# A change to a kernel

A Trainium2 kernel in raw Bass. Each change is traced through the code before it is run; then its result is given, and at the end why.

## The inputs

From the reference program:

~~~python
kernel_name = 'mk_conv_preact_d2_conv_nchw256_r2_dc9fe8'
~~~

The reference program's inputs, by name, type and shape:

~~~text
x: float32 [2, 128, 128, 128]
L0_conv_Wa: float32 [128, 128]
L0_conv_ba: float32 [128]
L0_conv_Wb: float32 [128, 128]
L0_conv_bb: float32 [128]
L0_conv_Wg: float32 [128, 128]
L0_conv_bg: float32 [128]
L0_conv_Wo: float32 [128, 128]
L0_conv_bo: float32 [128]
L1_conv_w_off: float32 [18, 128, 3, 3]
L1_conv_b_off: float32 [18]
L1_conv_w_def: float32 [128, 128, 3, 3]
~~~

## The kernel

This version passes the check below. Parts that the changes do not touch are left out, as marked.

~~~python
from contextlib import ExitStack
import concourse.bass as bass
from concourse import mybir
IMGS, CH, HH, WW = 2, 128, 128, 128
P = 128
GC = 4
GROUPS = IMGS * CH // GC
GPI = CH // GC
FG = GC * WW
TAPS, NOFF = 9, 18
REACH = 2
MARGIN = REACH + 1
BR, WC = 4, 6
BPI = HH // BR
BANDS = IMGS * BPI
WINDOWS = -(-WW // WC)
LASTC = WW - (WINDOWS - 1) * WC
SRC_R, SRC_C = BR + 2 * MARGIN, WC + 2 * MARGIN
NEAR_C = WC + 2 * REACH
# ... lines 20 to 25 stand in the diff
BELOW_ALL = -1e30
EPS = 1e-5
TINY = 1e-30
# ... lines 29 to 33 left out
F16 = mybir.dt.float16
# ... lines 35 to 38 left out
RAW_AT = 96
CONST_AT = RAW_AT + NOFF
SUM_ROWS = CONST_AT + 3
TROWS = 3
# ... lines 43 to 45 left out
BAND_STEPS, ROW_STEPS = 12, 2 + 4 * TAPS
# ... lines 47 to 50 left out
AXIS_ROWS = 32
OWN = 3 * TAPS
PIXEL_SCALE, WEIGHT_TOP = 128.0, 8192.0
DEF, OFF = 0, 1
def wait(eng, sem, n):
    if isinstance(n, int) and n <= 0:
        return
    eng.wait_ge(sem, n)
def over(eng, first, last, end, step, body):
    for n in range(first):
        body(n, n % step)
    count = (end - first - last) // step * step
    with eng.Fori(0, count // step) as i:
        for u in range(step):
            body(i * step + (first + u), (first + u) % step)
    for n in range(first + count, end):
        body(n, n % step)
def preact_conv_kernel(nc, x, Wa, ba, Wb, bb, Wg, bg, Wo, bo, w_off, b_off, w_def,
                       ident_d, group_mask_d, select_d, select_all_d, coords_d, out):
    with ExitStack() as ctx:
        def sb(name, shape, dt=F32):
# ... lines 72 to 78 stand in the diff
        bank = [pairs[0][:, 0], pairs[0][:, 1], pairs[1][:, 0], pairs[1][:, 1]]
        bank += [ctx.enter_context(nc.psum_tensor(f"bank{i}", [P, 512], F32))[:]
                 for i in range(4, 8)]
        XR, BATCH = 8, 4
# ... lines 83 to 89 left out
        w_abg_hi, w_abg_lo = (sb(n, [P, 3, P], F16) for n in ("w_abg_hi", "w_abg_lo"))
# ... lines 91 to 94 left out
        xT_hi, xT_lo = (sb(n, [P, FG], F16) for n in ("xT_hi", "xT_lo"))
# ... lines 96 to 98 left out
        bias_off = sb("bias_off", [P, 1])
        w_hi, w_lo = (sb(n, [P, TAPS, P], F16) for n in ("w_hi", "w_lo"))
        woff_hi, woff_lo = (sb(n, [P, TAPS, 32], F16) for n in ("woff_hi", "woff_lo"))
# ... lines 102 to 108 stand in the diff
        weights = sb("weights", [P, 2, TAPS, BW])
        xg = (weights[:, 1].rearrange("p k c -> p (k c)")[:, 0:XR * FG]
              .rearrange("p (s c) -> p s c", s=XR))
# ... lines 112 to 117 left out
        z = sb("z", [P, 2, PADC, SRC_R])
# ... lines 119 to 123 left out
        x1g = (hy_flat[:, 0:BATCH * GC * PADC]
               .rearrange("p (s f w) -> p s f w", s=BATCH, f=GC))
        pad_rows = hx_flat[:, 0:MARGIN * PADC]
# ... lines 127 to 131 left out
        devs2 = sb("devs2", [P, GROUPS])
        vare2 = sb("vare2", [P, GROUPS])
        picked = sb("picked", [P, 2, IMGS, GPI])
# ... lines 135 to 144 stand in the diff
        zT = sb("zT", [P, 2, WINDOWS, P])
        w_defs = zT[:, 0, 0:TAPS, :]
        zT_flat = zT[:, 1].rearrange("p w c -> p (w c)")
# ... lines 148 to 162 left out
        res = x_bo
# ... lines 164 to 168 left out
        norm_now = sb("norm_now", [P, 2])
# ... lines 170 to 188 left out
        pad_out = sem("pad_out")
# ... lines 190 to 215 left out
        x1_ready = sem("x1_ready")
        bn2_done = sem("bn2_done")
# ... lines 218 to 232 stand in the diff
        hat_out = [sem(f"hat_out{s}") for s in range(2)]
        hat_in = [sem(f"hat_in{g}") for g in range(TROWS)]
# ... lines 235 to 245 left out
        y_ready = sem("y_ready")
        y_out = [sem(f"y_out{s}") for s in range(2)]
# ... lines 248 to 252 left out
        g_raw_in, g_row_in, g_res_in, g_y_out = (sem(f"g_{n}") for n in ("raw_in", "row_in",
# ... lines 254 to 256 left out
        g_step, g_z_ready, g_coords_ready, g_row_ready, g_zT_ready = (
            sem(f"g_{n}") for n in ("step", "z_ready", "coords_ready", "row_ready", "zT_ready"))
        g_weights_ready, g_added, g_y_ready = (
            sem(f"g_{n}") for n in ("weights_ready", "added", "y_ready"))
        def after_wait(eng):
            eng.sem_inc(waits_taken, 1)
        def general(eng, band, per_band, at_start=None, before_image=None, before_band=None):
            eng.wait_ge(flags_ready, 2)
            needed = eng.value_load(any_flag[:], min_val=0, max_val=1)
            with eng.If(needed != 0):
                if at_start:
                    at_start()
                with eng.Fori(0, IMGS) as img:
                    if before_image:
                        before_image()
                    with eng.Fori(0, BPI) as b:
# ... lines 273 to 278 left out
                        with eng.Else():
                            for semaphore, count in per_band:
                                eng.sem_inc(semaphore, count)
# ... lines 282 to 291 left out
        B_T, B_A, B_B, B_G, B_AB, B_O, B_ST, B_W = range(8)
        B_OFF, B_CONV, B_ZT, B_S = 2, 3, (4, 5), (6, 7)
# ... lines 294 to 298 left out
        def sampled_pair(b):
            return bank[B_S[b]][:, 0:TAPS * 2 * WC * BR].rearrange("p (k c) -> p k c", k=TAPS)
        ORDER = [(step[0], int(step[1:])) for step in (
# ... lines 302 to 318 stand in the diff
            def load_x(g, s):
                wait(sp, x_turned, g - XR + 1)
                wait(sp, xbo_ready, g - XR + 1)
                sp.dma_start(xg[:, s, :].rearrange("p (f w) -> p f w", f=GC),
                             x_groups[bass.ds(g, 1)].rearrange("g h f w -> (g h) f w")
# ... lines 324 to 326 left out
            for dst, src in ((w_abg[:, 0], Wa), (w_abg[:, 1], Wb), (w_abg[:, 2], Wg), (w_o[:], Wo),
# ... lines 328 to 332 left out
                sp.dma_start(dst, src).then_inc(in_f32, 16)
# ... lines 334 to 343 left out
            sp.dma_start(ramps[CONST_AT:SUM_ROWS, :], coords_d[0:3]).then_inc(in_select, 16)
            for axis, size in enumerate((SRC_R, SRC_C)):
# ... lines 346 to 348 left out
                for g in range(TROWS):
                    at = g * TROWS * size
                    sp.dma_start(
                        chosen[CONST_AT:CONST_AT + 1, axis, at:at + TROWS * size]
                        .rearrange("p (o k) -> p o k", k=TROWS),
                        select_d[axis * AXIS_ROWS + OWN:axis * AXIS_ROWS + OWN + 1]
                        .rearrange("p (k g) (c r) -> p g c r k", g=TROWS, r=SRC_R)
                        [:, g, 0:(1, SRC_C)[axis], 0:(SRC_R, 1)[axis], :]
                        .rearrange("p c r k -> p (c r) k"),
                        allow_slow_non_contiguous=True).then_inc(in_select, 16)
            sp.wait_ge(pad_set, 1)
            for b in range(IMGS):
# ... lines 361 to 366 stand in the diff
                             .rearrange("g r f w -> (g r) f w"),
                             x1g[:, s % BATCH]).then_inc(x1_out[s % BATCH], 16)
            def group(g, s):
                if isinstance(g, int) and g == 5:
                    sp.wait_ge(select_set, SELECT_STEPS - 1)
                    sp.dma_start(chosen[RAW_AT:RAW_AT + NOFF], chosen[0:NOFF]
                                 ).then_inc(in_select, 16)
                if not isinstance(g, int) or g + XR < GROUPS:
                    load_x(g + XR, s)
                if not isinstance(g, int) or g > 0:
                    store_x1(g - 1, (s - 1) % XR)
            over(sp, XR, XR, GROUPS, XR, group)
# ... lines 379 to 396 stand in the diff
                             .rearrange("b c q -> (b c) q"), y[:, s, :]).then_inc(y_out[s], 16)
            def spread_hats(n, s):
                sp.wait_ge(hat_out[s], landed(n, s, 32))
                for g in range(TROWS):
                    wait(sp, weights_ready, TAPS * (n - 1) + TROWS * (g + 1))
                    rows = [hat_rows[0][s, g].rearrange("(o r) c -> o r c", o=1),
                            hat_rows[1][s, g, g:g + NEAR_C].rearrange("(r o) c -> r o c", o=1)]
                    for dst, src in zip((hy_flat, hx_flat), rows):
                        sp.dma_start(dst[g * SRC_R:(g + NEAR_C) * SRC_R,
# ... lines 406 to 429 stand in the diff
                sp.dma_start(w_defs, w_def).then_inc(g_w_in, 16)
# ... lines 431 to 437 stand in the diff
                                    MARGIN:MARGIN + WW]
                             .rearrange("b c r w -> (b c) r w")).then_inc(g_res_in, 16)
                with sp.Fori(0, HH) as h:
                    sp.wait_ge(g_row_ready, n * HH + h + 1)
                    sp.dma_start(row_in, x1_pad[bass.ds(img, 1), :, bass.ds(h + MARGIN, 1),
                                                   MARGIN:MARGIN + WW]
                                 .rearrange("b c r w -> (b c) (r w)")).then_inc(g_row_in, 16)
                sp.wait_ge(g_y_ready, n + 1)
                sp.dma_start(out_v[bass.ds(img, 1), :, bass.ds(b * BW, BW)]
# ... lines 447 to 452 left out
        def _(pe):
# ... lines 454 to 469 left out
            def turn(g, s):
# ... lines 471 to 475 left out
                for f in range(GC):
                    mm = nc.tensor.transpose(bank[B_T][:, f * P:(f + 1) * P],
                                             xg[:, s, f * WW:(f + 1) * WW], ident[:])
                mm.then_inc(x_turned, 1)
            def gate(g):
                wait(pe, gated_ready, g + 1)
                wait(pe, x1_ready, g)
                for f in range(GC):
                    mm = nc.tensor.matmul(bank[B_O][:, f * P:(f + 1) * P],
                                          gated[:, f * P:(f + 1) * P], w_o[:],
                                          start=True, stop=True)
                mm.then_inc(o_done, 1)
# ... lines 488 to 491 left out
            for j in range(3):
                mm = nc.tensor.transpose(bank[B_W][0:1, j * P:(j + 1) * P], abg_most[:, j:j + 1],
                                         ident[:])
            mm.then_inc(abg, 1)
# ... lines 496 to 500 left out
            def group(g, s):
                known = isinstance(g, int)
# ... lines 503 to 516 left out
                for f in range(GC):
                    columns = slice(f * P, (f + 1) * P)
                    for i, (part, w) in enumerate(((xT_hi, w_abg_hi), (xT_hi, w_abg_lo),
                                                   (xT_lo, w_abg_hi))):
                        mm = nc.tensor.matmul(bank[B_B][:, columns], part[:, columns], w[:, 1],
                                              start=(i == 0), stop=(i == 2))
                mm.then_inc(b_done, 1)
                nc.tensor.matmul(bank[B_G], w_abg_hi[:, 2], xT_lo[:], start=False,
                                 stop=True).then_inc(g_done, 1)
                ahead = batch_ahead(g, s)
# ... lines 527 to 535 left out
                for f in range(GC):
                    mm = nc.tensor.matmul(bank[B_AB][:, f * P:(f + 1) * P],
                                          bm[:, f * P:(f + 1) * P], aT[:, f * P:(f + 1) * P],
                                          start=True, stop=True)
                mm.then_inc(ab_done, 1)
                if known and g == 4:
                    pe.wait_ge(scaling, 4)
                    for j in (DEF, OFF):
                        mm = nc.tensor.transpose(bank[B_W][0:1, j * P:(j + 1) * P],
                                                 w_most[:, j:j + 1], ident[:])
                    mm.then_inc(scaling, 1)
# ... lines 547 to 559 left out
            def conv(n, u, k):
                if k == 0:
                    wait(pe, lows_ready, PAIRS * (n + 1))
                    wait(pe, y_ready, n)
                for w_part, part in ((w_hi, samples_hi), (w_lo, samples_hi), (w_hi, samples_lo)):
                    mm = nc.tensor.matmul(bank[B_CONV], w_part[:, k, :], part[:, u, k, :],
                                          start=(k == 0 and (w_part, part) == (w_hi, samples_hi)),
                                          stop=(k == TAPS - 1 and part is samples_lo))
# ... lines 568 to 580 stand in the diff
                if p == 0:
                    wait(pe, weights_ready, TAPS * (n + 1))
                    a, v = zT_copied(n, TGROUPS - 1)
# ... lines 584 to 586 left out
                for w in (2 * p, 2 * p + 1):
                    cols = min(WC, WW - w * WC)
                    at = (w % 2) * BR * WC
                    mm = nc.tensor.matmul(
                        sampled_pair(b)[:, :, at:at + BR * cols],
# ... lines 592 to 594 left out
                mm.then_inc(sampled, 1)
            def turn_windows(n, u, g):
                if g == 0:
                    wait(pe, z_ready, n + 1)
# ... lines 599 to 605 left out
                for w in ws:
                    mm = nc.tensor.transpose(
# ... lines 608 to 610 left out
                mm.then_inc(z_turned, 1)
            def convolve_offsets(u):
                q = 4
                for k in range(TAPS):
                    ky, kx = k // 3, k % 3
                    at = 32 * (k % q)
                    mm = nc.tensor.matmul(
# ... lines 618 to 623 left out
            def convolve_offset_parts():
# ... lines 625 to 627 left out
                for i, (w, pixels, k) in enumerate(products):
                    ky, kx = k // 3, k % 3
                    at = 32 * (i % q)
                    mm = nc.tensor.matmul(
# ... lines 632 to 635 left out
            def offsets(n, u, _):
                wait(pe, z_lo_ready, n + 1)
                wait(pe, off_evicted, n)
# ... lines 639 to 654 left out
            nc.tensor.transpose(bank[B_OFF][0:1, 0:BANDS], far_band[:],
                                ident[0:BANDS, 0:BANDS]).then_inc(far_step, 1)
            def far_band_products(img, b, n):
# ... lines 658 to 662 left out
                with pe.Fori(0, HH) as h:
# ... lines 664 to 667 left out
                    for k in range(TAPS):
                        for d in range(2):
                            mm = nc.tensor.matmul(pairs[0][:, d, :],
                                                  select_all[0:KROWS, 2 * k + d, :],
                                                  parts[0:KROWS, :], start=True, stop=True)
                        mm.then_inc(g_coord_done, 1)
# ... lines 674 to 679 left out
                for k in range(TAPS):
                    mm = nc.tensor.matmul(bank[B_CONV], w_defs[:, k, :], samples[:, k, :],
                                          start=(k == 0), stop=(k == TAPS - 1))
                mm.then_inc(g_conv_done, 1)
# ... lines 684 to 689 left out
        def _(act):
            act.wait_ge(in_f32, 160)
            def norm_x(g, s):
# ... lines 693 to 698 left out
                nc.scalar.activation(xT[:], bank[B_T], ACT.Identity,
                                     bias=nbias[:, s // BATCH, s % BATCH:s % BATCH + 1],
                                     scale=rstd[:, s // BATCH, s % BATCH:s % BATCH + 1]
# ... lines 702 to 708 left out
            def group(g, s):
                ahead = not isinstance(g, int) or g + 1 < GROUPS
                if ahead:
# ... lines 712 to 714 left out
                nc.scalar.activation(aT[:], bank[B_A], ACT.Identity, bias=bias_a[:],
                                     scale=abg_unscale[:, 0:1]).then_inc(aT_ready, 1)
                if ahead:
                    high_x(g + 1)
                act.wait_ge(g_done, g + 1)
                wait(act, gated_ready, g)
                nc.scalar.activation(gT[:], bank[B_G], ACT.Sigmoid, bias=bias_g[:],
# ... lines 722 to 737 stand in the diff
                act.wait_ge(z_ready, n + 1)
                wait(act, off_done, n)
                nc.scalar.activation(z_hi[:], z[:, u, MARGIN - 1:MARGIN + 1 + WW,
                                                MARGIN - 1:MARGIN + 1 + BR],
# ... lines 742 to 748 stand in the diff
                                     ).then_inc(off_evicted, 1)
            def distances(n, u, _):
                act.wait_ge(located, n + 1)
                wait(act, hats_ready, n)
                wait(act, reached, n)
                nc.scalar.activation(dist[:], pairs[0][:], ACT.Abs).then_inc(dist_ready, 1)
            def store_hats(n, u, _):
                wait(act, hats_ready, n + 1)
                for axis, rows in enumerate((Y_ROWS, X_ROWS)):
                    act.dma_start(hat_rows[axis][u].rearrange("g r (k c) -> (g r k) c", k=TROWS),
                                  hats[0:rows, axis, :]).then_inc(hat_out[u], 16)
            def copy_samples(n, u, p):
# ... lines 761 to 765 left out
                nc.scalar.activation(samples_hi[:, u, :, c0:c1], sampled_pair(b)[:, :, 0:c1 - c0],
                                     ACT.Copy, scale=PIXEL_SCALE).then_inc(samples_ready, 1)
            def copy_windows(n, u, g):
# ... lines 769 to 797 left out
        def _(dve):
# ... lines 799 to 809 left out
            def deviations(c, s):
# ... lines 811 to 814 left out
                nc.vector.tensor_tensor(dev[:, s], mv[:, s, :, 0], mg[:, s, :, 0],
                                        ALU.subtract).then_inc(dev_ready, 1)
                dve.wait_ge(dev_ready, c + 1)
                nc.vector.tensor_tensor(dev2[:, s], dev[:, s], dev[:, s],
                                        ALU.mult).then_inc(dev2_ready, 1)
            def variance(c, s):
                dve.wait_ge(var_summed, c + 1)
                nc.vector.scalar_tensor_tensor(
                    out=spread[:, s], in0=bank[B_ST][:, 2 * BATCH:3 * BATCH], scalar=EPS,
                    in1=mg[:, s, :, 1], op0=ALU.add, op1=ALU.add).then_inc(spread_ready, 1)
                dve.wait_ge(spread_ready, c + 1)
                nc.vector.tensor_scalar(vare[:, s], spread[:, s], PIXEL_SCALE ** -2, None,
                                        ALU.mult).then_inc(vare_ready, 1)
            def norm_bias(c, s):
                dve.wait_ge(rstd_ready, c + 1)
                nc.vector.scalar_tensor_tensor(
                    out=nbias[:, s], in0=mg[:, s, :, 0], scalar=-1.0,
                    in1=rstd[:, s], op0=ALU.mult, op1=ALU.mult).then_inc(nb_ready, 1)
            def add_x(g, s):
# ... lines 834 to 841 left out
                nc.vector.tensor_tensor(
                    h, bank[B_O].rearrange("p (f w) -> p f w", f=GC),
                    x_bo[:, s % 2, :].rearrange("p (f w) -> p f w", f=GC),
                    ALU.add).then_inc(x1_ready, 1)
# ... lines 846 to 855 left out
            def scale_abg():
# ... lines 857 to 881 left out
                nc.vector.tensor_tensor(w_abg_lo[:], w_abg_work[:], w_abg_hi[:],
                                        ALU.subtract).then_inc(abg, 1)
            def scale_weights(g):
                if g == 2:
                    dve.wait_ge(in_def, 32)
                    dve.wait_ge(in_off, IN_OFF)
                    for j in (DEF, OFF):
                        nc.vector.scalar_tensor_tensor(
                            out=w_work[j], in0=w_flat[j], scalar=-1.0, in1=w_flat[j],
                            op0=ALU.mult, op1=ALU.max).then_inc(scaling, 1)
# ... lines 892 to 896 left out
                elif g == 4:
                    dve.wait_ge(select_set, 2)
                    for axis, size in enumerate((SRC_R, SRC_C)):
                        for t in range(TROWS):
                            at = t * TROWS * size
                            ins = nc.vector.tensor_copy(
                                chosen[0:RAW_AT, axis, at:at + TROWS * size]
                                .rearrange("p (o k) -> p o k", k=TROWS),
                                select_all[0:RAW_AT, :, 0:size]
                                .rearrange("p (k g d) o -> p g d o k", g=TROWS, d=2)[:, t, axis])
                        ins.then_inc(select_set, 1)
                    for q in range(0, RAW_AT, 32):
                        nc.vector.tensor_copy(chosen[q:q + 32, 0, RAW_AT:RAW_AT + NOFF],
# ... lines 910 to 913 left out
                        w_top[:], bank[B_W][0:1, 0:2 * P].rearrange("p (j c) -> p j c", j=2),
                        AX.X, ALU.max).then_inc(scaling, 1)
# ... lines 916 to 922 stand in the diff
                    nc.vector.tensor_scalar(w_top_all[:], bank[B_W][:, 0:2], TINY, None,
                                            ALU.max).then_inc(scaling, 1)
            for g in range(XA):
# ... lines 926 to 928 left out
                if g == BATCH - 1:
# ... lines 930 to 942 left out
                    nc.vector.memset(pad_rows, BELOW_ALL).then_inc(pad_set, 1)
# ... lines 944 to 950 left out
            def group(g, s):
                known = isinstance(g, int)
                ahead = not known or g + XA < GROUPS
# ... lines 954 to 960 left out
                nc.vector.scalar_tensor_tensor(
# ... lines 962 to 965 left out
                    op0=ALU.mult, op1=ALU.add).then_inc(bm_ready, 1)
# ... lines 967 to 985 left out
                nc.vector.tensor_tensor(gated[:], bank[B_AB], gT[:],
                                        ALU.mult).then_inc(gated_ready, 1)
# ... lines 988 to 1003 left out
            nc.vector.tensor_tensor(devs[:], mv2[:, :, 0], mg2[:, :, 0],
                                    ALU.subtract).then_inc(final, 1)
            dve.wait_ge(final, 3)
            nc.vector.tensor_tensor(devs2[:], devs[:], devs[:], ALU.mult).then_inc(final, 1)
            dve.wait_ge(final, 5)
            nc.vector.scalar_tensor_tensor(
                out=vare2[:], in0=bank[B_ST][:, 2 * GROUPS:3 * GROUPS], scalar=EPS,
                in1=mg2[:, :, 1], op0=ALU.add, op1=ALU.add).then_inc(final, 1)
            dve.wait_ge(final, 6)
            for j, per_group in enumerate((vare2[:], mg2[:, :, 0])):
                nc.vector.tensor_tensor(
                    picked[:, j], per_group.rearrange("p (b g) -> p b g", b=IMGS),
                    group_mask[:].rearrange("p (b g) -> p b g", b=1)
                    .broadcast_to([P, IMGS, GPI]), ALU.mult).then_inc(final, 1)
            dve.wait_ge(final, 8)
            for j in range(2):
                nc.vector.tensor_reduce(stats_c[:, j, :], picked[:, j], AX.X,
                                        ALU.add).then_inc(final, 1)
            dve.wait_ge(final, 11)
            nc.vector.scalar_tensor_tensor(
                out=norm_c[:, 1, :], in0=stats_c[:, 1, :], scalar=-1.0, in1=norm_c[:, 0, :],
                op0=ALU.mult, op1=ALU.mult).then_inc(final, 1)
            dve.wait_ge(final, 12)
            for j in range(2):
                nc.vector.tensor_copy(
# ... lines 1029 to 1047 stand in the diff
                    dve.wait_ge(hat_out[1 - u], landed(n - 1, 1 - u, 32))
                nc.vector.tensor_scalar(hats[:], dist[:], -1.0, 0.0, ALU.add,
                                        ALU.min).then_inc(hats_ready, 1)
                nc.vector.tensor_reduce(farthest[RAW_AT:CONST_AT, bass.ds(n, 1)],
                                        dist[RAW_AT:CONST_AT, 0, :], AX.X,
                                        ALU.max).then_inc(reached, 1)
            def copy_samples_lo(n, u, p):
# ... lines 1055 to 1058 left out
                c0, c1 = 2 * p * WC * BR, min(2 * (p + 1) * WC * BR, BW)
                nc.vector.scalar_tensor_tensor(
                    out=samples_lo[:, u, :, c0:c1], in0=sampled_pair(b)[:, :, 0:c1 - c0],
                    scalar=PIXEL_SCALE, in1=samples_hi[:, u, :, c0:c1],
                    op0=ALU.mult, op1=ALU.subtract).then_inc(lows_ready, 1)
            def split_z(n, u, _):
                dve.wait_ge(z_hi_ready, n + 1)
                nc.vector.scalar_tensor_tensor(
# ... lines 1067 to 1069 left out
                    op1=ALU.subtract).then_inc(z_lo_ready, 1)
            def copy_windows(n, u, g):
# ... lines 1072 to 1078 left out
                                      bank[B_ZT[1]][0:WPIX, 0:c * P]).then_inc(zT_v, 1)
            def add_x1(n, u, k):
# ... lines 1081 to 1112 stand in the diff
            dve.sem_inc(far_step, 1)
            dve.wait_ge(far_step, 2)
            nc.vector.tensor_reduce(far_band[:], bank[B_OFF][0:BANDS, 0:P], AX.X,
                                    ALU.max).then_inc(far_step, 1)
            dve.wait_ge(far_step, 4)
            nc.vector.tensor_reduce(far_any[:], bank[B_OFF][0:1, 0:BANDS], AX.X,
                                    ALU.max).then_inc(far_step, 1)
            nc.vector.tensor_scalar(flags[:], bank[B_OFF][0:1, 0:BANDS], float(REACH),
# ... lines 1121 to 1126 left out
            def first_row():
                nc.vector.memset(band_row[:], -1.0 - BR).then_inc(band_row_set, 1)
            def next_row(img, n):
                dve.wait_ge(band_row_set, img + n + 1)
                nc.vector.tensor_scalar(band_row[:], band_row[:], float(BR), None,
                                        ALU.add).then_inc(band_row_set, 1)
                dve.wait_ge(band_row_set, img + n + 2)
                after_wait(dve)
            def far_band_weights(img, b, n):
                steps = n * (BAND_STEPS + HH * ROW_STEPS)
                def step(ins, j, base=None):
                    ins.then_inc(g_step, 1)
                    dve.wait_ge(g_step, (steps if base is None else base) + j)
                dve.wait_ge(g_raw_in, 16 * n + 16)
# ... lines 1141 to 1150 stand in the diff
                                             ALU.add), 3)
                for j in (1, 2, 3):
                    step(nc.vector.tensor_tensor(
                        offs, bank[B_OFF][32 * j:32 * j + NOFF, :], offs, ALU.add), 3 + j)
                step(nc.vector.tensor_copy(parts[PART0:PART0 + NOFF, :], offs), 7)
                step(nc.vector.tensor_tensor(rest, offs, parts[PART0:PART0 + NOFF, :],
                                             ALU.subtract), 8)
                step(nc.vector.tensor_copy(middle, rest), 9)
                step(nc.vector.tensor_tensor(parts[PART2:PART2 + NOFF, :], rest, middle,
                                             ALU.subtract), 10)
# ... lines 1161 to 1165 left out
                with dve.Fori(0, HH) as h:
                    row = n * HH + h
                    at = (n * (BAND_STEPS + HH * ROW_STEPS) + BAND_STEPS) + h * ROW_STEPS
# ... lines 1169 to 1174 left out
                    nc.vector.tensor_copy(row_zT, bank[B_CONV][:, 0:P]).then_inc(g_zT_ready, 1)
                    for k in range(TAPS):
# ... lines 1177 to 1187 left out
                        nc.vector.tensor_tensor(far_weights, far_hats[:, 0, :],
                                                far_hats[:, 1, :],
                                                ALU.mult).then_inc(g_weights_ready, 1)
                        dve.wait_ge(g_sampled, row * TAPS + k + 1)
                        nc.vector.tensor_tensor(samples[:, k, :], bank[B_S[0]],
                                                samples[:, k, :], ALU.add).then_inc(g_added, 1)
# ... lines 1194 to 1197 left out
                nc.vector.tensor_tensor(
# ... lines 1199 to 1201 left out
                    ALU.add).then_inc(g_y_ready, 1)
# ... lines 1203 to 1210 left out
        def _(pool):
# ... lines 1212 to 1222 left out
            def low_x(g):
                wait(pool, xT_hi_ready, g + 1)
                nc.gpsimd.tensor_tensor(xT_lo[:], xT[:], xT_hi[:],
                                        ALU.subtract).then_inc(xT_lo_ready, 1)
            low_x(0)
            def group(g, s):
# ... lines 1229 to 1235 left out
                nc.gpsimd.tensor_tensor(
# ... lines 1237 to 1239 left out
                    ALU.add).then_inc(xbo_ready, 1)
                if batch_ahead(g, s):
                    inverse_root(*batch_ahead(g, s))
                step = g - (GROUPS - XR) if isinstance(g, int) else None
# ... lines 1244 to 1247 left out
                elif step == 1:
                    pool.wait_ge(scaling, 9)
                    for j in (DEF, OFF):
                        nc.gpsimd.tensor_scalar(
                            w_work[j], w_flat[j], w_scale[:, j:j + 1], WEIGHT_TOP,
                            ALU.mult, ALU.mult).then_inc(scaling, 1)
# ... lines 1254 to 1257 left out
                elif step == 3:
                    pool.wait_ge(scaling, 13)
                    for j in (DEF, OFF):
                        nc.gpsimd.tensor_tensor(w_los[j], w_split[j], w_his[j],
                                                ALU.subtract).then_inc(scaling, 1)
                    nc.gpsimd.tensor_scalar(
                        unscale[:], w_top_all[:], 1 / (PIXEL_SCALE * WEIGHT_TOP), None,
                        ALU.mult).then_inc(scaling, 1)
# ... lines 1266 to 1269 left out
            def weigh(n, u, k):
# ... lines 1271 to 1275 left out
                nc.gpsimd.tensor_tensor(weights[0:WPIX, u, tap, :], hy_all[0:WPIX, k, :],
                                        hx_all[0:WPIX, k, :], ALU.mult).then_inc(weights_ready, 1)
# ... lines 1278 to 1281 left out
def kernel(x, L0_conv_Wa, L0_conv_ba, L0_conv_Wb, L0_conv_bb, L0_conv_Wg, L0_conv_bg, L0_conv_Wo,
# ... lines 1283 to 1289 left out
    select = np.zeros((2 * AXIS_ROWS, TAPS, WPIX), np.float32)
# ... lines 1291 to 1323 left out
~~~

## The check

Each version is built for the chip and then run in the instruction-level simulator with its race detector on. The run must end, and the outputs must be finite and agree with the reference within bounds. A version can fail by a data race, a semaphore race, a deadlock, NaN or inf, wrong values, a read of memory that it has not written, or a refusal by the build. The simulator fills memory that was never written with NaN and refuses most reads of bytes that still belong to an earlier tile.

## Change 1, to the kernel above

~~~diff
--- before.py
+++ after.py
@@ -20,6 +20,8 @@
 WPIX = SRC_R * SRC_C
 PADR = HH + 2 * MARGIN
 PADC = (WINDOWS - 1) * WC + SRC_C
+BLOCKS = -(-PADR // BR)
+RING = 9
 BW = BR * WW
 PAIRS = WINDOWS // 2
 TGROUPS = -(-WINDOWS // 4)
@@ -72,7 +74,7 @@
             return ctx.enter_context(nc.sbuf_tensor(name, shape, dt))
         def sem(name):
             return ctx.enter_context(nc.semaphore(name))
-        x1_pad = nc.dram_tensor("x1_pad", [IMGS, CH, PADR, PADC], F32, kind="Internal").ap()
+        x1_pad = nc.dram_tensor("x1_pad", [IMGS, CH, BLOCKS * BR, PADC], F32, kind="Internal").ap()
         hat_rows = [nc.dram_tensor("hat_y", [2, TROWS, SRC_R, CHUNK], F32, kind="Internal").ap(),
                     nc.dram_tensor("hat_x", [2, TROWS, SRC_C, CHUNK], F32, kind="Internal").ap()]
         pairs = [ctx.enter_context(nc.psum_tensor(f"pair{i}", [P, 2, 512], F32)) for i in range(2)]
@@ -102,7 +104,7 @@
         w_most = sb("w_most", [P, 2])
         w_top = sb("w_top", [1, 2])
         w_top_all, w_scale, unscale = (sb(n, [P, 2]) for n in ("w_top_all", "w_scale", "unscale"))
-        select = sb("select", [SUM_ROWS, 2, P], F16)
+        select = sb("select", [SUM_ROWS, 2, P])
         ramps = sb("ramps", [P, BW], BF16)
         BR2 = XR // BATCH
         XA = 6
@@ -135,10 +137,10 @@
         stats_c = sb("stats_c", [P, 2, IMGS])
         norm_c = sb("norm_c", [P, 2, IMGS])
         norm_band = sb("norm_band", [P, 2, IMGS, BPI])
-        raw = sb("raw", [P, 2, SRC_R * PADC])
+        raw = sb("raw", [P, RING * BR, PADC])
+        far_raw = raw[:, 0:SRC_R, :].rearrange("p r w -> p (r w)")
         z_hi, z_lo = (sb(n, [P, WW + 2, BR + 2], F16) for n in ("z_hi", "z_lo"))
         offs4 = sb("offs4", [P, BW])
-        offs_hi, offs_lo = (sb(n, [SUM_ROWS, BW], F16) for n in ("offs_hi", "offs_lo"))
         farthest = sb("farthest", [P, BANDS])
         dist = sb("dist", [P, 2, BW])
         hats = sb("hats", [P, 2, BW])
@@ -218,15 +220,12 @@
         mv1_ready = sem("mv1_ready")
         mv2_ready = sem("mv2_ready")
         final = sem("final")
-        raw_in = [sem(f"raw_in{s}") for s in range(2)]
-        res_in = [sem(f"res_in{s}") for s in range(2)]
+        raw_in = [sem(f"raw_in{s}") for s in range(RING)]
         z_ready = sem("z_ready")
         z_hi_ready = sem("z_hi_ready")
         z_lo_ready = sem("z_lo_ready")
         off_done = sem("off_done")
         off_evicted = sem("off_evicted")
-        off_high = sem("off_high")
-        off_split = sem("off_split")
         located = sem("located")
         dist_ready = sem("dist_ready")
         reached = sem("reached")
@@ -302,17 +301,24 @@
             "k0 O0 s0 s1 Q0 k1 s2 T0 k2 s3 H0 T1 T2 k3 s4 T3 s5 T4 k4 T5 c0 s6 c1 z0 k5 s7 "
             "c2 c3 z1 k6 s8 c4 c5 k7 s9 c6 k8 s10 c7 c8").split()]
         def landed(n, u, step):
-            return step * (n // 2 + 1) if isinstance(n, int) else (n - u) * (step // 2) + step
+            return step * (n // 2 + 1)
+        def first_block(n):
+            return n + (BLOCKS - BPI) * (n // BPI)
+        def last_band(block):
+            return block // BLOCKS * BPI + min(block % BLOCKS, BPI - 1)
+        def block_landed(block):
+            return raw_in[block % RING], 16 * (block // RING + 1)
         def bands(eng, stages, prologue):
             prologue()
             def band(n, u):
                 for kind, j in ORDER:
                     ahead = {"c": -1, "s": 0, "k": 1, "T": 1, "O": 2, "Q": 2, "H": 2, "z": 3}[kind]
-                    if isinstance(n, int) and not 0 <= n + ahead < BANDS:
+                    if not 0 <= n + ahead < BANDS:
                         continue
                     if kind in stages:
                         stages[kind](n + ahead, (u + ahead) % 2, j)
-            over(eng, 3, 4, BANDS + 1, 2, band)
+            for n in range(BANDS + 1):
+                band(n, n % 2)
         block = ctx.enter_context(nc.Block())
         @block.sync
         def _(sp):
@@ -361,6 +367,8 @@
                 for r in (0, PADR - MARGIN):
                     sp.dma_start(x1_pad[b, :, r:r + MARGIN, :].rearrange("c r w -> c (r w)"),
                                  pad_rows).then_inc(pad_out, 16)
+                sp.dma_start(x1_pad[b, :, PADR:, :].rearrange("c r w -> c (r w)"),
+                             pad_rows[:, 0:(BLOCKS * BR - PADR) * PADC]).then_inc(pad_out, 16)
             def store_x1(g, s):
                 wait(sp, x1_ready, g + 1)
                 sp.dma_start(x1_groups[bass.ds(g, 1), MARGIN:MARGIN + HH]
@@ -379,18 +387,16 @@
             store_x1(GROUPS - 1, (GROUPS - 1) % XR)
             for s in range(BATCH):
                 sp.wait_ge(x1_out[s], 16 * GROUPS // BATCH)
-            sp.wait_ge(pad_out, 16 * 2 * IMGS)
-            def load_raw(n, s):
-                wait(sp, z_ready, n - 1)
-                sp.dma_start(raw[:, s, :],
-                             x1_pad[bass.ds(n // BPI, 1), :, bass.ds(n % BPI * BR, SRC_R), :]
-                             .rearrange("b c r w -> (b c) (r w)")).then_inc(raw_in[s], 16)
-            def load_res(n, s):
-                wait(sp, y_ready, n - 1)
-                sp.dma_start(res[:, s, :].rearrange("p (r w) -> p r w", r=BR),
-                             x1_pad[bass.ds(n // BPI, 1), :, bass.ds(n % BPI * BR + MARGIN, BR),
-                                    MARGIN:MARGIN + WW]
-                             .rearrange("b c r w -> (b c) r w")).then_inc(res_in[s], 16)
+            sp.wait_ge(pad_out, 16 * 3 * IMGS)
+            def load_block(block):
+                if block >= IMGS * BLOCKS:
+                    return
+                if block >= RING:
+                    sp.wait_ge(y_ready, last_band(block - RING) + 1)
+                slot = block % RING
+                sp.dma_start(raw[:, slot * BR:(slot + 1) * BR, :].rearrange("p r w -> p (r w)"),
+                             x1_pad[block // BLOCKS, :, block % BLOCKS * BR:(block % BLOCKS + 1) * BR, :]
+                             .rearrange("c r w -> c (r w)")).then_inc(raw_in[slot], 16)
             def store_y(n, s):
                 wait(sp, y_ready, n + 1)
                 sp.dma_start(out_v[bass.ds(n // BPI, 1), :, bass.ds(n % BPI * BW, BW)]
@@ -406,24 +412,19 @@
                                          g * CHUNK:(g + 1) * CHUNK],
                                      src.broadcast_to([NEAR_C, SRC_R, CHUNK])
                                      ).then_inc(hat_in[g], 16)
-            load_raw(0, 0)
-            load_raw(1, 1)
-            load_raw(2, 0)
+            for block in range(RING):
+                load_block(block)
             sp.wait_ge(hats_cleared, 2)
             spread_hats(0, 0)
-            load_raw(3, 1)
             spread_hats(1, 1)
-            def band(n, s):
-                known = isinstance(n, int)
-                if not known or n + 4 < BANDS:
-                    load_raw(n + 4, s)
-                if not known or n >= 2:
-                    store_y(n - 2, s)
-                if not known or n < BANDS:
-                    load_res(n, s)
-                if not known or n + 2 < BANDS:
-                    spread_hats(n + 2, s)
-            over(sp, 2, 6, BANDS + 2, 2, band)
+            for n in range(BANDS + 2):
+                if n >= 2:
+                    store_y(n - 2, n % 2)
+                for block in range(IMGS * BLOCKS):
+                    if last_band(block) == n - 2:
+                        load_block(block + RING)
+                if n + 2 < BANDS:
+                    spread_hats(n + 2, n % 2)
             for s in range(2):
                 sp.wait_ge(y_out[s], 16 * BANDS // 2)
             def reload_weights():
@@ -431,7 +432,7 @@
                 sp.dma_start(w_offs, w_off).then_inc(g_w_in, 16)
                 sp.dma_start(select_all, select_all_d).then_inc(g_w_in, 16)
             def far_band_io(img, b, n):
-                sp.dma_start(raw[:, 0, :], x1_pad[bass.ds(img, 1), :, bass.ds(b * BR, SRC_R), :]
+                sp.dma_start(far_raw, x1_pad[bass.ds(img, 1), :, bass.ds(b * BR, SRC_R), :]
                              .rearrange("b c r w -> (b c) (r w)")).then_inc(g_raw_in, 16)
                 sp.dma_start(res[:, 0, :].rearrange("p (r w) -> p r w", r=BR),
                              x1_pad[bass.ds(img, 1), :, bass.ds(b * BR + MARGIN, BR),
@@ -568,13 +569,11 @@
                 if k == TAPS - 1:
                     mm.then_inc(conv_done, 1)
             def locate(n, u, _):
-                pe.wait_ge(off_split, n + 1)
+                pe.wait_ge(off_evicted, n + 1)
                 wait(pe, dist_ready, n)
                 for axis in range(2):
-                    nc.tensor.matmul(pairs[0][:, axis, :], select[:, axis, :],
-                                     offs_hi[:], start=True, stop=False)
-                    mm = nc.tensor.matmul(pairs[0][:, axis, :], select[0:CONST_AT, axis, :],
-                                          offs_lo[0:CONST_AT, :], start=False, stop=True)
+                    mm = nc.tensor.matmul(pairs[0][:, axis, :], select[:, axis, :],
+                                          offs4[0:SUM_ROWS, :], start=True, stop=True)
                 mm.then_inc(located, 1)
             def sample(n, u, p):
                 b = (PAIRS * u + p) % 2
@@ -722,16 +721,26 @@
                                      scale=abg_unscale[:, 2:3]).then_inc(gT_ready, 1)
             over(act, XR, XR, GROUPS, XR, group)
             def make_z(n, u, half):
-                columns = slice(half * (PADC // 2), (half + 1) * (PADC // 2))
+                block = first_block(n)
+                first = block % RING * BR
+                whole = min(SRC_R, RING * BR - first)
+                if whole == SRC_R:
+                    columns = slice(half * (PADC // 2), (half + 1) * (PADC // 2))
+                    rows, at = slice(0, SRC_R), first
+                else:
+                    columns = slice(0, PADC)
+                    rows, at = (slice(0, whole), first) if half == 0 else (slice(whole, SRC_R), 0)
                 if half == 0:
-                    act.wait_ge(raw_in[u], landed(n, u, 16))
+                    for needed in range(block, block + 3):
+                        act.wait_ge(*block_landed(needed))
                     wait(act, z_turned, TGROUPS * (n - 1))
                     wait(act, off_done, n - 1)
                 done = nc.scalar.activation(
-                    z[:, u, columns], raw[:, u, :].rearrange("p (r w) -> p w r", r=SRC_R)[:, columns],
+                    z[:, u, columns, rows],
+                    raw[:, at:at + rows.stop - rows.start, columns].rearrange("p r w -> p w r"),
                     ACT.Relu,
-                    bias=norm_band[:, 1].rearrange("p b n -> p (b n)")[:, bass.ds(n, 1)],
-                    scale=norm_band[:, 0].rearrange("p b n -> p (b n)")[:, bass.ds(n, 1)])
+                    bias=norm_band[:, 1].rearrange("p b n -> p (b n)")[:, n:n + 1],
+                    scale=norm_band[:, 0].rearrange("p b n -> p (b n)")[:, n:n + 1])
                 if half == 0:
                     return
                 done.then_inc(z_ready, 1)
@@ -742,7 +751,7 @@
                                      ACT.Copy, scale=PIXEL_SCALE).then_inc(z_hi_ready, 1)
             def evict_offsets(n, u, _):
                 act.wait_ge(off_done, n + 1)
-                wait(act, off_split, n)
+                wait(act, located, n)
                 nc.scalar.activation(offs4[0:CONST_AT, :], bank[B_OFF][0:CONST_AT, :], ACT.Identity,
                                      bias=bias_off[0:CONST_AT, :],
                                      scale=unscale[0:CONST_AT, OFF:OFF + 1]
@@ -916,7 +925,7 @@
                 elif g == 6:
                     dve.wait_ge(in_select, IN_SELECT + 16)
                     nc.vector.tensor_copy(select[:], chosen[0:SUM_ROWS])
-                    nc.vector.tensor_copy(offs_hi[RAW_AT:SUM_ROWS, :],
+                    nc.vector.tensor_copy(offs4[RAW_AT:SUM_ROWS, :],
                                           ramps[RAW_AT:SUM_ROWS, :]).then_inc(select_set, 1)
                 elif g == 7:
                     dve.wait_ge(scaling, 7)
@@ -1029,19 +1038,11 @@
                     norm_band[:, j],
                     norm_c[:, j, :].rearrange("p (b n) -> p b n", n=1)
                     .broadcast_to([P, IMGS, BPI])).then_inc(final, 1)
-            dve.wait_ge(pad_out, 16 * 2 * IMGS)
+            dve.wait_ge(pad_out, 16 * 3 * IMGS)
             nc.vector.memset(hx_flat, 0.0).then_inc(hats_cleared, 1)
             for r in range(BATCH):
                 dve.wait_ge(x1_out[r], 16 * GROUPS // BATCH)
             nc.vector.memset(hy_flat, 0.0).then_inc(hats_cleared, 1)
-            def split_offsets(n, u, _):
-                dve.wait_ge(off_evicted, n + 1)
-                wait(dve, located, n)
-                nc.vector.tensor_copy(offs_hi[0:CONST_AT, :], offs4[0:CONST_AT, :]
-                                      ).then_inc(off_high, 1)
-                dve.wait_ge(off_high, n + 1)
-                nc.vector.tensor_tensor(offs_lo[0:CONST_AT, :], offs4[0:CONST_AT, :],
-                                        offs_hi[0:CONST_AT, :], ALU.subtract).then_inc(off_split, 1)
             def make_hats(n, u, _):
                 dve.wait_ge(dist_ready, n + 1)
                 if not isinstance(n, int) or n > 0:
@@ -1081,32 +1082,32 @@
                 if k < TAPS - 1:
                     return
                 dve.wait_ge(conv_done, n + 1)
-                if isinstance(n, int):
-                    dve.wait_ge(res_in[u], landed(n, u, 16))
-                    wait(dve, y_out[u], 16 * (n // 2))
-                else:
-                    dve.wait_ge(res_in[u], (n - u) * 8 + 16)
-                    dve.wait_ge(y_out[u], (n - u) * 8)
-                nc.vector.scalar_tensor_tensor(
-                    out=y[:, u, :].rearrange("p (r w) -> p r w", r=BR),
-                    in0=bank[B_CONV].rearrange("p (w r) -> p r w", r=BR), scalar=unscale[:, DEF:DEF + 1],
-                    in1=res[:, u, :].rearrange("p (r w) -> p r w", r=BR),
-                    op0=ALU.mult, op1=ALU.add).then_inc(y_ready, 1)
+                wait(dve, y_out[u], 16 * (n // 2))
+                at = (first_block(n) % RING * BR + MARGIN) % (RING * BR)
+                whole = min(BR, RING * BR - at)
+                for r0, r1, src in ((0, whole, at), (whole, BR, 0)):
+                    if r0 == r1:
+                        continue
+                    added = nc.vector.scalar_tensor_tensor(
+                        out=y[:, u, :].rearrange("p (r w) -> p r w", r=BR)[:, r0:r1],
+                        in0=bank[B_CONV].rearrange("p (w r) -> p r w", r=BR)[:, r0:r1],
+                        scalar=unscale[:, DEF:DEF + 1],
+                        in1=raw[:, src:src + r1 - r0, MARGIN:MARGIN + WW],
+                        op0=ALU.mult, op1=ALU.add)
+                added.then_inc(y_ready, 1)
             def prologue():
                 dve.wait_ge(scaling, W_STEPS)
                 split_z(0, 0, 0)
-                split_offsets(0, 0, 0)
                 for g in range(TGROUPS):
                     copy_windows(0, 0, g)
                 make_hats(0, 0, 0)
                 split_z(1, 1, 0)
-                split_offsets(1, 1, 0)
                 make_hats(1, 1, 0)
                 split_z(2, 0, 0)
             def split_next(n, u, half):
                 if half == 1:
                     split_z(n, u, 0)
-            bands(dve, {"c": add_x1, "O": split_offsets, "Q": make_hats, "s": copy_samples_lo, "T": copy_windows,
+            bands(dve, {"c": add_x1, "Q": make_hats, "s": copy_samples_lo, "T": copy_windows,
                         "z": split_next}, prologue)
             dve.wait_ge(reached, BANDS)
             after_wait(dve)
@@ -1141,10 +1142,10 @@
                 step(nc.vector.tensor_copy(
                     norm_now[:], norm_band[:].rearrange("p j b n -> p j (b n)")
                     [:, :, bass.ds(n, 1)].rearrange("p j n -> p (j n)")), 1)
-                step(nc.vector.tensor_scalar(raw[:, 0, :], raw[:, 0, :], norm_now[:, 0:1],
+                step(nc.vector.tensor_scalar(far_raw, far_raw, norm_now[:, 0:1],
                                              norm_now[:, 1:2], ALU.mult, ALU.add), 2)
                 nc.vector.tensor_scalar(
-                    z[:, 0], raw[:, 0, :].rearrange("p (r w) -> p w r", r=SRC_R), 0.0, None,
+                    z[:, 0], far_raw.rearrange("p (r w) -> p w r", r=SRC_R), 0.0, None,
                     ALU.max).then_inc(g_z_ready, 1)
                 dve.wait_ge(g_off_done, n + 1)
                 step(nc.vector.tensor_scalar(offs, bank[B_OFF][0:NOFF, :], bias_off[0:NOFF, :], None,
~~~

### Trace

1. The hunks, in order.
- Constants: adds `BLOCKS` and `RING`. PADR = 134, PADC = 21*6+12 = 138, so BLOCKS = 34, BANDS = 64, BPI = 32.
- `x1_pad` grows to 136 rows.
- `select` becomes F32.
- `raw` becomes [P, 36, 138], with a view `far_raw`; `offs_hi` and `offs_lo` go.
- Semaphores: `raw_in` becomes nine; `res_in`, `off_high` and `off_split` go.
- Helpers `first_block`, `last_band`, `block_landed`; `bands` is fully unrolled.
- Third pad DMA; the `pad_out` totals become 96.
- SP loads four-row blocks, and the residual load goes.
- `far_band_io` and the far weights use `far_raw`.
- `locate` does one matmul per axis from `offs4`.
- `make_z` reads the ring; `evict_offsets` waits on `located`.
- The DVE g==6 copy targets `offs4`; `split_offsets` goes; `add_x1` reads the residual from the ring.

2. Space. `raw` goes from 2*1380*4 = 11040 to 36*138*4 = 19872 bytes, `select` from 512 to 1024, and 2048 bytes of `offs_hi`/`offs_lo` go: net +7296. Many allocations are left out, so the total cannot be formed; some risk stays. Semaphores change by 9-6 = +3, against the 256 on the core, of which some are reserved.

3. Pad rows. The new DMA writes rows 134 and 135 from `pad_rows[:, 0:276]`, inside the 414 columns. Three DMAs for each of two images give 96, matched by both printed waits. DVE's `memset(hx_flat, 0.0)` still follows that wait, so the source is not cleared early. Every row a block load reads is written: 0–2 and 131–133 by the old pads, 3–130 by `store_x1`, 134–135 by the new pad. Band 31 uses rows 124..133, so the last two rows never reach z.

4. Block numbering. `first_block(n)` is n in image 0 and n+2 in image 1: band 32 gives 34, row 0 of image 1. A band needs rows 4b..4b+9, which is three blocks, exactly what `for needed in range(block, block + 3)` waits for. Band 63 needs 65, 66, 67; there are 68 blocks. `last_band(31)`, `last_band(32)` and `last_band(33)` are all 31, and block 67 gives 63.

5. Could a load overwrite a live slot? Block k+9 goes into block k's slot after `sp.wait_ge(y_ready, last_band(block - RING) + 1)`. The last readers of block k are `make_z` and `add_x1` of band `last_band(k)`. The z read precedes z_ready, window turning, sampling, convolution and `conv_done`, which DVE waits for before it increments `y_ready`. The residual read is in the incrementing instructions. Where `add_x1` issues two, only the second increments, but both run on the VectorE queue, strict FIFO in the Trainium skill. Is FIFO issue enough for the first part's completion? That skill says a DVE op does not start until the pipe empties, but its DVE page warns that this is not a data-visibility fence. The exposure here is an earlier read against a load that is sent only after the second instruction completes and SP reacts, not a read of the just-written tail. The first part's y row is likewise stored only after the later instruction's increment. No concrete overlap follows.

6. Could the residual read miss its DMA, now that `res_in` is gone? DVE reads rows 4b+3..4b+6, blocks f and f+1. ACT waited for both blocks at full counts before z of the same band, and DVE reaches `add_x1` only through `conv_done` of that band. The chain closes it. A slot counts 16 per load, with one load in flight, and the next waits on `y_ready`, so no two loads can fill one threshold.

7. Does the ring starve the lookahead? Iteration n runs z for band n+3 and c for band n-1. An ordinary band needs block n+5, replacing n-4: easy. At the image edge n=29, band 32 needs block 36, replacing 27, released by `y_ready` 28, which is c of iteration 28. SP issues it at trip 29 after `spread_hats(30, ...)` of trip 28, which needs only H and weights from iteration 28. At n=30, block 37 replaces 28, released in iteration 29. At n=33, band 36 needs block 40, replacing 31, released by band 31, c of iteration 32. At n=34, block 41 replaces 32, also band 31. Trip 33 loads 40, 41, 42 together. No wait points at its own iteration, so the closest margin is one iteration and no cycle forms. At the tail, `block >= IMGS * BLOCKS` returns.

8. Wrap in `make_z`. Slots 0–6 hold ten rows contiguously: slot 6 starts at 24 and ends at 34. Slot 7 starts at 28, whole=8, so half 0 writes z rows 0..7 and half 1 rows 8..9 from raw row 0. Slot 8 starts at 32 and splits 4 and 6. Both halves use all 138 columns, so all of z is written, and `done.then_inc(z_ready, 1)` follows half 1. Operand shapes [P, 138, 8] and [P, 138, 2] match.

9. Wrap in `add_x1`. Slot 7 gives at=31, whole=4, one instruction; slot 8 gives at=35, whole=1, then rows 1..3 from raw row 0. The conv bank view (w r) is sliced along r consistently. One operand is PSUM, the other SBUF, as the Trainium skill requires of a VectorE instruction (its PSUM page: at most one PSUM tensor input).

10. Offsets. Rows 0..113 of `offs4` come from ACT each band; rows 114..116 come only from the g==6 copy. ACT writes `[0:CONST_AT]`, so the constants survive the printed writers. All 117 rows read by the matmul are written. Both operands are F32, output 512 columns, one bank for each axis, with `start=True`. Dropping the fp16 split loses no precision in the operands. Whether hidden aliases touch `offs4` cannot be shown.

11. Can `wait(act, located, n)` deadlock? In steady order, band n's eviction follows `distances(n-1)` on ACT, which already waited for `located` n. The left-out prologue could differ, but `evict_offsets(1)` waits for off_done 2, which needs DVE `split_z(1, 1, 0)`, which follows `make_hats(0, 0, 0)`, which needs `dist_ready` 1. So `located` has reached 1 by then in any order that ran before. The wait also protects `offs4` from being overwritten while PE reads it.

12. Unrolling. `landed` loses only its symbolic branch; n is now always an integer. `store_y(n - 2, n % 2)` runs for bands 0..63, and the `y_out` counts match `16 * (n // 2)`. SP waits for both `y_out` totals before the far path reuses rows 0..9 of `raw`.

13. Weighing. The riskiest access is the ring load at the image edge; `sp.wait_ge(y_ready, last_band(block - RING) + 1)` closes it for reuse and the one-iteration margin for progress. What remains is unseen: SBUF room for 7296 bytes and hidden uses of renamed buffers. The printed lines forecast a pass.

Verdict before the run: it passes the check (chance of passing: 79 in 100).

### Result

The version passed the check. It also gave the right result on a Trainium2 chip.

## Why change 1 passed

A near version deadlocked:

~~~text
DeadlockException: Deadlock detected!
simulate(): machine quiescent with 53 timeline(s) still parked — deadlock:
  core 0 I-12607: parked on SemWait { wait: SyncWait { sync_type: semaphore, id: 157, ant_name: Some("raw_in4"), wait_mode: sem_ge_imm, wait_value: Some(80), wait_reg: None }, receive_overhead_ns: 4 }
  core 0 I-16130: parked on SemWait { wait: SyncWait { sync_type: semaphore, id: 181, ant_name: Some("samples_ready"), wait_mode: sem_ge_imm, wait_value: Some(327), wait_reg: None }, receive_overhead_ns: 7 }
[cut]
~~~

From that version to this one:

~~~diff
--- before.py
+++ after.py
@@ -22,5 +22,5 @@
 PADC = (WINDOWS - 1) * WC + SRC_C
 BLOCKS = -(-PADR // BR)
-RING = 8
+RING = 9
 BW = BR * WW
 PAIRS = WINDOWS // 2
~~~

The place where this could most easily break is the image edge. There `first_block` goes from 31 to 34, skipping two block numbers because `BLOCKS - BPI` is 34 - 32, so the lookahead reaches two blocks further than elsewhere.

In iteration 29, ACT runs `z0` for band 32, which needs blocks 34, 35 and 36. With `RING = 9`, block 36 replaces block 27. The line `sp.wait_ge(y_ready, last_band(block - RING) + 1)` then waits for 28, which `c8` of band 27 gives in iteration 28.

The near version had `RING = 8`. Block 36 has slot 4 and threshold 16 * (36 // 8 + 1) = 80, as in the message's `raw_in4` wait. It replaces block 28, so SP needs `y_ready` 29, from `c8` of band 28 in iteration 29. In `ORDER`, `s7` and `c8` stand after `z0`. The parked `samples_ready` value 327 is 29 * 11 + 8, which is `s7` of band 29; ACT increments it only after `z0`. The message does not name the engines; the second waiter is likely DVE in `copy_samples_lo`, which must pass before its `c8`. That closes the cycle.

The deciding rule comes from the code: a slot's release must not depend on work that each engine's order places after the read it feeds.

The trace in hindsight. The forecast was right. Step 7 decided it: "block 36, replacing 27, released by `y_ready` 28, which is c of iteration 28". Recounted, that holds, as do blocks 37, 40 and 41 and the margin of one iteration. Step 2 rested on left-out allocations, and its net of 7296 bytes recounts correctly; the pass settles that the build found room. Step 10 left open hidden aliases of `offs4`; the simulator pass and the right result on the chip show no harm from one. Step 11's steady-order sentence rests on left-out stage wiring, but its prologue argument uses printed lines.

To carry over. When a ring of loaded blocks replaces double buffering, trace at the image boundary which iteration releases each slot, and check that this release does not come after the read that needs the new block in the engines' own order.
